# A change to a kernel

A Trainium2 kernel in Tile. Each change is traced through the code before it is run; then its result is given, and at the end why.

## The inputs

From the reference program:

~~~python
kernel_name = 'mk_gnn_resnorm_d1_gnn_r8_99b27d'
_drawn_inputs = setup_inputs
def setup_inputs(seed: int=0):
    np.random.seed(seed)
    _w = jnp.asarray
    def _rec_inputs():
        import jax
        import jax.numpy as jnp
        _gk = jax.random.key(seed)
        x = -0.0003713 + 1 * jax.random.normal(jax.random.fold_in(_gk, 1), (6250, 128), jnp.float32)
        _s = jax.random.randint(jax.random.fold_in(_gk, 2), (100000,), 0, 6250, jnp.int32)
        _d = jax.random.randint(jax.random.fold_in(_gk, 3), (100000,), 0, 6250, jnp.int32)
        _loop = jnp.arange(6250, dtype=jnp.int32)
        src = jnp.concatenate([_s, _d, _loop])
        dst = jnp.concatenate([_d, _s, _loop])
        _o = jnp.argsort(dst, stable=True)
        src = src[_o]
        dst = dst[_o]
        edge_attr_128 = 5.93493e-05 + 1.00006 * jax.random.normal(jax.random.fold_in(_gk, 11), (206250, 128), jnp.float32)
        return (x, src, dst, edge_attr_128)
    x, src, dst, edge_attr_128 = _rec_inputs()
    def _L0_gnn_setup():
        import jax, jax.numpy as jnp
        import numpy as np
        N_NODES = 12500
        N_EDGES = 75000
        HIDDEN = 128
        key = jax.random.key(seed)
        ks = jax.random.split(key, 12)
        s = 0.05
        x = jax.random.normal(ks[0], (N_NODES, HIDDEN), dtype=jnp.float32)
        edge_index = jax.random.randint(ks[1], (2, N_EDGES), 0, N_NODES, dtype=jnp.int64)
        edge_features = jax.random.normal(ks[2], (N_EDGES, HIDDEN), dtype=jnp.float32)
        global_feat = jax.random.normal(ks[3], (1, HIDDEN), dtype=jnp.float32)
        W_c = jax.random.normal(ks[4], (3 * HIDDEN, HIDDEN), dtype=jnp.float32) * s
        b_c = jnp.zeros((HIDDEN,), dtype=jnp.float32)
        W1 = jax.random.normal(ks[5], (HIDDEN, HIDDEN), dtype=jnp.float32) * s
        b1 = jnp.zeros((HIDDEN,), dtype=jnp.float32)
        W2 = jax.random.normal(ks[6], (HIDDEN, HIDDEN), dtype=jnp.float32) * s
        b2 = jnp.zeros((HIDDEN,), dtype=jnp.float32)
        W3 = jax.random.normal(ks[7], (HIDDEN, HIDDEN), dtype=jnp.float32) * s
        b3 = jnp.zeros((HIDDEN,), dtype=jnp.float32)
        return {'x': x, 'edge_index': edge_index, 'edge_features': edge_features, 'global_feat': global_feat, 'W_c': W_c, 'b_c': b_c, 'W1': W1, 'b1': b1, 'W2': W2, 'b2': b2, 'W3': W3, 'b3': b3}
    _L0_gnn_all = _L0_gnn_setup()
    _L0_gnn_in = {k: v for k, v in _L0_gnn_all.items() if k in ('global_feat', 'W_c', 'b_c', 'W1', 'b1', 'W2', 'b2', 'W3', 'b3')}
    del _L0_gnn_all
    return {'x': x, 'src': src, 'dst': dst, 'edge_attr_128': edge_attr_128, 'L0_gnn_global_feat': _L0_gnn_in['global_feat'], 'L0_gnn_W_c': _L0_gnn_in['W_c'], 'L0_gnn_b_c': _L0_gnn_in['b_c'], 'L0_gnn_W1': _L0_gnn_in['W1'], 'L0_gnn_b1': _L0_gnn_in['b1'], 'L0_gnn_W2': _L0_gnn_in['W2'], 'L0_gnn_b2': _L0_gnn_in['b2'], 'L0_gnn_W3': _L0_gnn_in['W3'], 'L0_gnn_b3': _L0_gnn_in['b3']}
def setup_inputs(seed=0):
    import zlib
    import numpy as np
    out = dict(_drawn_inputs(seed))
    spreads = {'L0_gnn_b_c': (0.0, 0.8),
     'L0_gnn_b1': (0.0, 0.8),
     'L0_gnn_b2': (0.0, 0.303),
     'L0_gnn_b3': (0.0, 0.1)}
    factors = {}
    for name, (base, spread) in spreads.items():
        noise = np.random.default_rng([zlib.crc32(name.encode()), seed]).standard_normal(out[name].shape)
        drawn = base * np.exp(spread * noise) if base else spread * noise
        out[name] = jnp.asarray(drawn.astype(out[name].dtype))
    for name, factor in factors.items():
        out[name] = (out[name] * factor).astype(out[name].dtype)
    return out
~~~

## The kernel

This version passes the check below. Lines that stand in the diff are not repeated here, as marked.

~~~python
from contextlib import ExitStack
import concourse.bass as bass
import concourse.tile as tile
from concourse import mybir
from concourse._compat import with_exitstack
F32 = mybir.dt.float32
BF16 = mybir.dt.bfloat16
I32 = mybir.dt.int32
U8 = mybir.dt.uint8
AF = mybir.ActivationFunctionType
ALU = mybir.AluOpType
DVE = mybir.EngineType.DVE
# ... lines 13 to 23 stand in the diff
    tc: tile.TileContext,
    x: bass.AP,
    src: bass.AP,
    edge_attr: bass.AP,
    global_feat: bass.AP,
    w_c: bass.AP,
    b_c: bass.AP,
    w1: bass.AP,
    b1: bass.AP,
    w2: bass.AP,
    b2: bass.AP,
    w3: bass.AP,
    b3: bass.AP,
    out: bass.AP,
):
    nc = tc.nc
    N, D = x.shape
    E = edge_attr.shape[0]
    assert D == P and E >= P
# ... lines 43 to 261 stand in the diff
        away = work.tile([P, 4 * P], F32, name="away")
        nc.scalar.activation(away[:, :w], z_ps[:, :w], AF.Abs, bias=bias)
        nc.scalar.activation(away[:, :w], away[:, :w], AF.Exp, scale=-1.0)
        nc.scalar.activation(away[:, :w], away[:, :w], AF.Ln, bias=ones[:, :1])
        h = work.tile([P, 4 * P], F32, name=name)
        nc.vector.tensor_scalar(h[:, :w], z_ps[:, :w], bias, 0.0, op0=ALU.add, op1=ALU.max)
        nc.vector.tensor_add(h[:, :w], h[:, :w], away[:, :w])
        return h
    def project(wt, rhs, w):
        z_ps = ps.tile([P, 4 * P], F32, name="z_ps", bufs=3)
        nc.tensor.matmul(z_ps[:, :w], wt, rhs, start=True, stop=True)
# ... lines 273 to 278 stand in the diff
                         start=False, stop=True)
        comb = work.tile([P, 4 * P], F32, name="comb")
        nc.scalar.activation(comb[:, :w], comb_ps[:, :w], AF.Identity, bias=c_bias)
        h1 = softplus(project(w_sb["w1"], comb[:, :w], w), cols[:, 1:2], w, "h1")
        h2 = softplus(project(w_sb["w2"], h1[:, :w], w), cols[:, 2:3], w, "h2")
        y = work.tile([P, 4, D], F32, name="y")
        stats = work.tile([P, 4, nc.vector.BN_STATS_DIM], F32, name="stats")
        mv = work.tile([P, 4, nc.vector.BN_AGGR_DIM], F32, name="mv")
        rstd = work.tile([P, 3, 4], F32, name="rstd")
        for q0 in range(0, w, P):
            q, r = q0 // P, min(P, w - q0)
# ... lines 290 to 296 stand in the diff
            if lo == hi:
                continue
            v, g, t = (rstd[:r, i, lo:hi] for i in range(3))
            nc.vector.tensor_scalar(v, mv[:r, lo:hi, 1], EPS, None, op0=ALU.add)
            nc.scalar.activation(g, v, AF.Ln)
            nc.scalar.activation(g, g, AF.Exp, scale=-0.5)
            nc.vector.tensor_mul(t, g, g)
            nc.vector.tensor_mul(t, t, v)
            nc.vector.tensor_scalar(t, t, -0.5, 1.5, op0=ALU.mult, op1=ALU.add)
            nc.vector.tensor_mul(g, g, t)
            for q in range(lo, hi):
                nc.vector.tensor_scalar(y[:r, q, :], y[:r, q, :], mv[:r, q, 0:1],
                                        rstd[:r, 1, q:q + 1], op0=ALU.subtract, op1=ALU.mult)
            m0 = n0 + lo * P
            nc.sync.dma_start(
                out[m0:m0 + (hi - lo) * r, :].rearrange("(b p) d -> p b d", p=r), y[:r, lo:hi, :])
_PRE = "L0_gnn_"
_INS = ["x", "src", "edge_attr_128"] + [
    _PRE + n for n in ("global_feat", "W_c", "b_c", "W1", "b1", "W2", "b2", "W3", "b3")]
def kernel(**inputs):
    import numpy as np
    import concourse.bacc as bacc
    from concourse.bass_utils import run_bass_kernel_spmd
    nc = bacc.Bacc("TRN2", target_bir_lowering=False, num_devices=1)
    arrays, args = {}, []
    for name in _INS:
        a = np.ascontiguousarray(inputs[name])
        arrays[f"in_{name}"] = a
        args.append(nc.dram_tensor(f"in_{name}", a.shape, mybir.dt.from_np(a.dtype),
                                   kind="ExternalInput").ap())
    args.append(nc.dram_tensor("out_0", inputs["x"].shape, F32, kind="ExternalOutput").ap())
    with tile.TileContext(nc) as tc:
        kernel_body(tc, *args)
    r = run_bass_kernel_spmd(nc, [arrays], core_ids=[0])
    return r.results[0]["out_0"]
~~~

## The check

Each version is built for the chip and then run in the instruction-level simulator with its race detector on. The run must end, and the outputs must be finite and agree with the reference within bounds. A version can fail by a data race, a semaphore race, a deadlock, NaN or inf, wrong values, a read of memory that it has not written, or a refusal by the build. The simulator fills memory that was never written with NaN and refuses most reads of bytes that still belong to an earlier tile. Tile gives a tile its slot at its first write; tiles of one tag take their slots in the order in which the code first writes them, while other ready work may be reordered; a deadlock over slots is found when the kernel is built.

## Change 1, to the kernel above

~~~diff
--- before.py
+++ after.py
@@ -13,11 +13,12 @@
 PSUM = bass.MemoryType.PSUM
 P = 128
 LOAD_COLS = 9
-GROUP_COLS = 90
-SUB = 2
-SC = SUB * P
-SC_PER_LOAD = 8
 EPS = 1e-5
+GROUPS = ((64, 1), (192, 2), (384, 2), (384, 2), (288, 2), (144, 2), (92, 1), (64, 1))
+CHUNK_ROWS = 1024
+FILL = 12
+POS_COLS = 8
+ROW_COLS = 64
 @with_exitstack
 def kernel_body(
     ctx: ExitStack,
@@ -43,219 +44,400 @@
     NB = N // P + 1
     T, R = divmod(E, P)
     TC = T + (R > 0)
-    NSC = (E + NB * (SC - 1)) // SC
-    ROWS = NSC * SC
     W = D + 1
+    groups = []
+    c0 = 0
+    for size, sub in GROUPS:
+        c1 = min(TC, c0 + size)
+        if c1 > c0:
+            nsc = ((c1 - c0) * P + NB * (sub * P - 1)) // (sub * P)
+            groups.append((c0, c1, sub, nsc))
+        c0 = c1
+    assert c0 == TC
+    G = len(groups)
+    assert all(nsc * sub * P <= 1 << 16 for _, _, sub, nsc in groups)
+    NSC_MAX = max(g[3] for g in groups)
+    C_MAX = max(g[1] - g[0] for g in groups)
     const = ctx.enter_context(tc.tile_pool(name="const", bufs=1))
-    iota_f = const.tile([P, P], F32, name="iota_f")
-    nc.gpsimd.iota(iota_f, pattern=[[1, P]], base=0, channel_multiplier=0,
+    dram = ctx.enter_context(tc.tile_pool(name="dram", bufs=1, space=bass.MemoryType.DRAM))
+    iota_f = const.tile([P, (G + 1) * P + 1], F32, name="iota_f")
+    nc.gpsimd.iota(iota_f, pattern=[[1, (G + 1) * P + 1]], base=0, channel_multiplier=0,
                    allow_small_or_imprecise_dtypes=True)
     part_f = const.tile([P, 1], F32, name="part_f")
     nc.gpsimd.iota(part_f, pattern=[[0, 1]], base=0, channel_multiplier=1,
                    allow_small_or_imprecise_dtypes=True)
-    ident = const.tile([P, P], F32, name="ident")
-    nc.vector.tensor_scalar(ident, iota_f, part_f, None, op0=ALU.is_equal)
-    after = const.tile([P, P], F32, name="after")
-    nc.vector.tensor_scalar(after, iota_f, part_f, None, op0=ALU.is_gt)
     ones = const.tile([P, P], F32, name="ones")
     nc.vector.memset(ones, 1.0)
-    offs = const.tile([1, NSC], I32, name="offs")
+    ones_h = const.tile([P, P], BF16, name="ones_h")
+    nc.vector.memset(ones_h, 1.0)
+    iota_h = const.tile([P, P], BF16, name="iota_h")
+    nc.vector.tensor_copy(iota_h, iota_f[:, :P])
+    after_h = const.tile([P, P], BF16, name="after_h")
+    nc.vector.tensor_scalar(after_h, iota_f[:, :P], part_f, None, op0=ALU.is_gt)
+    scale_h = const.tile([2, P], BF16, name="scale_h")
+    nc.vector.memset(scale_h, 1.0)
+    nc.vector.memset(scale_h[:1, :], 256.0)
+    ident = const.tile([P, P], F32, name="ident")
+    nc.vector.tensor_scalar(ident, iota_f[:, :P], part_f, None, op0=ALU.is_equal)
     sums_t = const.tile([P, NB * P], F32, name="sums_t")
-    nc.gpsimd.memset(sums_t, 0.0)
+    c_bias = const.tile([P, 1], F32, name="c_bias")
     wc_sb = const.tile([P, 3, D], F32, name="wc_sb")
-    nc.scalar.dma_start(wc_sb, w_c.rearrange("(k p) d -> p k d", p=P))
-    w_sb = {}
-    for name, w in (("w1", w1), ("w2", w2), ("w3", w3)):
-        w_sb[name] = const.tile([P, D], F32, name=f"{name}_sb")
-        nc.scalar.dma_start(w_sb[name], w)
+    w_sb = {n: const.tile([P, D], F32, name=f"{n}_sb") for n in ("w1", "w2", "w3")}
     cols = const.tile([P, 4], F32, name="cols")
-    for i, v in enumerate((b_c, b1, b2, global_feat.rearrange("o d -> (o d)"))):
-        nc.scalar.dma_start(cols[:, i:i + 1], v.rearrange("(p o) -> p o", o=1))
     b3_row = const.tile([1, D], F32, name="b3_row")
-    nc.scalar.dma_start(b3_row, b3.rearrange("(o d) -> o d", o=1))
-    c_bias = const.tile([P, 1], F32, name="c_bias")
-    dram = ctx.enter_context(tc.tile_pool(name="dram", bufs=1, space=bass.MemoryType.DRAM))
-    bucketed = dram.tile([ROWS + NB * SUB * P, W], F32, name="bucketed")
+    x_t = const.tile([P, N], F32, name="x_t")
+    rows_of = [nsc * sub * P for _, _, sub, nsc in groups]
+    place_rows = [rows_of[0]] + [max(rows_of[1 + i::2], default=0) for i in range(2)]
+    places = [dram.tile([r, W], F32, name=f"place{i}") for i, r in enumerate(place_rows) if r]
+    place_of = [0 if g == 0 else 1 + (g - 1) % 2 for g in range(G)]
+    def node_rows_of(pool, engine, n0, n):
+        t = pool.tile([P, 4, D], F32, name="x_sb")
+        if n // P:
+            engine.dma_start(t[:, :n // P, :],
+                             x[n0:n0 + n // P * P, :].rearrange("(b p) d -> p b d", p=P))
+        if n % P:
+            engine.dma_start(t[:n % P, n // P, :], x[n0 + n // P * P:n0 + n, :])
+        return t
     with ExitStack() as phase:
         keep = phase.enter_context(tc.tile_pool(name="keep", bufs=1))
-        scans = phase.enter_context(tc.tile_pool(name="scans", bufs=2))
-        rows_p = phase.enter_context(tc.tile_pool(name="rows", bufs=4))
+        per = phase.enter_context(tc.tile_pool(name="per", bufs=2))
+        hots_p = phase.enter_context(tc.tile_pool(name="in_block", bufs=3))
+        rows_p = phase.enter_context(tc.tile_pool(name="rows", bufs=5))
+        chunks_p = phase.enter_context(tc.tile_pool(name="chunks", bufs=4))
+        hots = phase.enter_context(tc.tile_pool(name="hots", bufs=2))
         ps = phase.enter_context(tc.tile_pool(name="ps", bufs=1, space=PSUM))
         src_i = keep.tile([P, TC], I32, name="src_i")
-        if R:
-            nc.vector.memset(src_i[:, T:TC], 0)
-        nc.sync.dma_start(src_i[:, :T], src[:P * T].rearrange("(p t) -> p t", p=P))
-        if R:
-            nc.sync.dma_start(src_i[:R, T:TC], src[P * T:].rearrange("(p o) -> p o", o=1))
-        ZR = 7
-        zeros = keep.tile([P, ZR * W], F32, name="zeros")
-        nc.gpsimd.memset(zeros, 0.0)
-        tail = (NSC - NB) * SC
-        for r0 in range(tail, ROWS, P * ZR):
-            k = min(ZR, (ROWS - r0) // P)
-            nc.sync.dma_start(
-                bucketed[r0:r0 + P * k, :].rearrange("(p k) c -> p (k c)", p=P),
-                zeros[:, :k * W],
-            )
-        node = keep.tile([P, TC], F32, name="node", tag="t0")
-        wrap = keep.tile([P, TC], F32, name="wrap", tag="t1")
-        nc.vector.tensor_copy(node, src_i)
-        nc.vector.tensor_scalar(wrap, node, 0.0, float(N), op0=ALU.is_lt, op1=ALU.mult)
-        nc.vector.tensor_add(node, node, wrap)
-        nc.vector.tensor_scalar(node, node, -1.0, float(N), op0=ALU.max, op1=ALU.min)
-        nc.vector.tensor_scalar(wrap, node, 0.0, float(N + 1), op0=ALU.is_lt, op1=ALU.mult)
-        nc.vector.tensor_add(src_i, node, wrap)
-        part_i = keep.tile([P, TC], I32, name="part_i", tag="t1")
         block = keep.tile([P, TC], BF16, name="block")
-        nc.vector.tensor_scalar(part_i, src_i, 7, None, op0=ALU.arith_shift_right)
-        nc.vector.tensor_copy(block, part_i)
-        if R:
-            none = keep.tile([P, 1], F32, name="none")
-            nc.vector.tensor_scalar(none, part_f, R - 0.5, 128.0, op0=ALU.is_gt, op1=ALU.mult)
-            nc.vector.tensor_add(block[:, T:TC], block[:, T:TC], none)
-        low_i = keep.tile([P, TC], I32, name="low_i", tag="t0")
         low = keep.tile([P, TC], F32, name="low")
-        nc.vector.tensor_scalar(low_i, src_i, P - 1, None, op0=ALU.bitwise_and)
-        nc.vector.tensor_copy(low, low_i)
-        in_block = keep.tile([P, NB, TC], U8, name="in_block")
-        count = keep.tile([P, NB], F32, name="count")
-        for b in range(NB):
-            nc.vector.tensor_scalar(in_block[:, b, :], block, float(b), None, op0=ALU.is_equal,
-                                    op1=ALU.add, accum_out=count[:, b:b + 1])
-        before_ps = ps.tile([P, NB], F32, name="before_ps")
-        nc.tensor.matmul(before_ps, after, count, start=True, stop=True)
-        total_ps = ps.tile([P, NB], F32, name="total_ps")
-        nc.tensor.matmul(total_ps, ones, count, start=True, stop=True)
-        total = keep.tile([P, NB], F32, name="total")
-        nc.vector.tensor_copy(total, total_ps)
-        size_i = keep.tile([P, NB], I32, name="size_i")
-        nc.vector.tensor_scalar(size_i, total, float(SC - 1), None, op0=ALU.add)
-        nc.vector.tensor_scalar(size_i, size_i, SC.bit_length() - 1, None,
-                                op0=ALU.arith_shift_right)
-        size = keep.tile([P, NB], F32, name="size")
-        nc.vector.tensor_copy(size, size_i)
-        end = keep.tile([P, NB], F32, name="end")
-        nc.vector.tensor_tensor_scan(end, ones[:, :NB], size, 0.0, op0=ALU.mult, op1=ALU.add)
-        start = keep.tile([P, NB], F32, name="start")
-        nc.vector.tensor_sub(start, end, size)
-        nc.vector.tensor_scalar(start, start, float(SC), None, op0=ALU.mult)
-        base = keep.tile([P, NB], F32, name="base")
-        nc.vector.scalar_tensor_tensor(base, start, -1.0, before_ps, op0=ALU.add, op1=ALU.add)
-        pad_f = keep.tile([P, NB, SUB], F32, name="pad_f")
-        pad_end = keep.tile([P, NB], F32, name="pad_end")
-        over = keep.tile([P, NB, SUB], F32, name="over")
-        spare = keep.tile([P, NB, SUB], F32, name="spare")
-        pad_i = keep.tile([P, NB, SUB], I32, name="pad_i")
-        nc.gpsimd.iota(spare, pattern=[[SUB * P, NB], [P, SUB]], base=ROWS, channel_multiplier=1,
-                       allow_small_or_imprecise_dtypes=True)
-        nc.vector.tensor_add(pad_end, start, total)
-        for k in range(SUB):
-            nc.vector.tensor_scalar(pad_f[:, :, k], pad_end, part_f, float(k * P),
-                                    op0=ALU.add, op1=ALU.add)
-            nc.vector.scalar_tensor_tensor(over[:, :, k], end, float(SC), pad_f[:, :, k],
-                                           op0=ALU.mult, op1=ALU.is_le)
-        nc.vector.tensor_sub(spare, spare, pad_f)
-        nc.vector.tensor_mul(spare, spare, over)
-        nc.vector.tensor_add(pad_i, pad_f, spare)
-        end_ps = ps.tile([NB, P], F32, name="end_ps")
-        nc.tensor.transpose(end_ps, end, ident)
-        end_t = keep.tile([NB, 1], F32, name="end_t")
-        nc.vector.tensor_copy(end_t, end_ps[:, :1])
-        chunk_f = keep.tile([NB, NSC], F32, name="chunk_f")
-        nc.gpsimd.iota(chunk_f, pattern=[[1, NSC]], base=0, channel_multiplier=0,
-                       allow_small_or_imprecise_dtypes=True)
-        nc.vector.tensor_scalar(chunk_f, chunk_f, end_t, None, op0=ALU.is_ge)
-        for c0 in range(0, NSC, 512):
-            c1 = min(NSC, c0 + 512)
-            ended = ps.tile([1, 512], F32, name="ended", bufs=2)
-            nc.tensor.matmul(ended[:, :c1 - c0], ones[:NB, :1], chunk_f[:, c0:c1],
-                             start=True, stop=True)
-            nc.vector.tensor_scalar(offs[:, c0:c1], ended[:, :c1 - c0], float(NB - 1), float(P),
-                                    op0=ALU.min, op1=ALU.mult)
-        def scatter(rows, index):
-            s = nc.gpsimd.indirect_dma_start(
-                out=bucketed[:, :], out_offset=bass.IndirectOffsetOnAxis(ap=index, axis=0),
-                in_=rows, in_offset=None)
-            tc.declare_no_dep(s.ins, group="scatter", reason="no two edges have one position")
-            tc.add_to_no_dep_group("scatter", s.ins)
-        for b in range(NB):
-            for k in range(SUB):
-                scatter(zeros[:, :W], pad_i[:, b, k:k + 1])
-        pos_f = keep.tile([P, TC], F32, name="pos_f", tag="t0")
-        nc.vector.memset(pos_f, 0.0)
-        pos = keep.tile([P, TC], I32, name="pos", tag="t1")
-        last = None
-        g0 = 0
-        while g0 < TC:
-            g1 = min(TC, g0 + GROUP_COLS)
-            if TC - g1 <= 1:
-                g1 = TC
-            n = g1 - g0
-            scan = scans.tile([P, NB, GROUP_COLS + 1], F32, name="scan")
-            for b in range(NB):
-                first = base[:, b:b + 1] if last is None else last[0][:, b, last[1] - 1:last[1]]
-                nc.vector.tensor_tensor_scan(scan[:, b, :n], ones[:, :n], in_block[:, b, g0:g1],
-                                             first, op0=ALU.mult, op1=ALU.add)
-                nc.vector.copy_predicated(pos_f[:, g0:g1], in_block[:, b, g0:g1], scan[:, b, :n])
-            last = (scan, n)
-            nc.vector.tensor_copy(pos[:, g0:g1], pos_f[:, g0:g1])
-            for c0 in range(g0, min(g1, T), LOAD_COLS):
-                k = min(LOAD_COLS, min(g1, T) - c0)
-                rows = rows_p.tile([P, LOAD_COLS, W], F32, name="rows")
+        chunk_i = keep.tile([NB, NSC_MAX], F32, name="chunk_i")
+        fill = keep.tile([P, FILL * W], F32, name="fill")
+        def node_codes(c0, c1):
+            n = c1 - c0
+            part = src_i[:, c0:c1]
+            node = per.tile([P, C_MAX], F32, name="node", bufs=1)[:, :n]
+            wrap = per.tile([P, C_MAX], F32, name="wrap", bufs=1)[:, :n]
+            nc.vector.tensor_copy(node, part)
+            nc.vector.tensor_scalar(wrap, node, 0.0, float(N), op0=ALU.is_lt, op1=ALU.mult)
+            nc.vector.tensor_add(node, node, wrap)
+            nc.vector.tensor_scalar(node, node, -1.0, float(N), op0=ALU.max, op1=ALU.min)
+            nc.vector.tensor_scalar(wrap, node, 0.0, float(N + 1), op0=ALU.is_lt, op1=ALU.mult)
+            nc.vector.tensor_add(part, node, wrap)
+            part_i = wrap.bitcast(I32)
+            nc.vector.tensor_scalar(part_i, part, 7, None, op0=ALU.arith_shift_right)
+            nc.vector.tensor_copy(block[:, c0:c1], part_i)
+            if R and c1 == TC:
+                none = keep.tile([P, 1], F32, name="none")
+                nc.vector.tensor_scalar(none, part_f, R - 0.5, 128.0, op0=ALU.is_gt, op1=ALU.mult)
+                nc.vector.tensor_add(block[:, T:TC], block[:, T:TC], none)
+            low_i = node.bitcast(I32)
+            nc.vector.tensor_scalar(low_i, part, P - 1, None, op0=ALU.bitwise_and)
+            nc.vector.tensor_copy(low[:, c0:c1], low_i)
+            for g, (a, b, _, _) in enumerate(groups):
+                a, b = max(a, c0), min(b, c1)
+                if a < b:
+                    nc.vector.tensor_scalar(low[:, a:b], low[:, a:b], float(1 + P * g), None,
+                                            op0=ALU.add)
+        def fill_rows(place, r0, r1):
+            for r in range(r0, r1, P * FILL):
+                k = min(FILL, (r1 - r) // P)
                 nc.sync.dma_start(
+                    places[place][r:r + P * k, :].rearrange("(p k) c -> p (k c)", p=P),
+                    fill[:, :k * W])
+        offs_of, pos_of = {}, {}
+        def positions(g):
+            c0, c1, sub, nsc = groups[g]
+            sc = sub * P
+            steps = []
+            parts = [(a, min(c1, a + P)) for a in range(c0, c1, P)]
+            in_block, n_sb, gb_row = {}, {}, {}
+            n_all = per.tile([P, 4, NB], BF16, name="n_all")
+            pos = per.tile([P, C_MAX], I32, name="pos")
+            pos_of[g] = pos
+            got = {}
+            def count(k):
+                a, b = parts[k]
+                n = b - a
+                ib = hots_p.tile([P, P, NB], BF16, name="ib")
+                in_block[k] = ib
+                nc.vector.tensor_tensor(
+                    ib[:, :n, :], block[:, a:b].unsqueeze(2).to_broadcast([P, n, NB]),
+                    iota_h[:, :NB].unsqueeze(1).to_broadcast([P, n, NB]), op=ALU.is_equal)
+            def count2(k):
+                n = parts[k][1] - parts[k][0]
+                n_ps = ps.tile([P, NB], F32, name="n_ps")
+                for b in range(NB):
+                    nc.tensor.matmul(n_ps[:n, b:b + 1], in_block[k][:, :n, b], ones_h[:, :1],
+                                     start=True, stop=True)
+                nc.scalar.copy(n_all[:n, k, :], n_ps[:n, :])
+            def totals():
+                small = ps.tile([P, 4, P], F32, name="small")
+                for k, (a, b) in enumerate(parts):
+                    nc.tensor.matmul(small[:, 0, :NB], ones_h[:b - a, :], n_all[:b - a, k, :],
+                                     start=(k == 0), stop=(k == len(parts) - 1))
+                size_i = per.tile([P, NB], I32, name="size_i")
+                size = per.tile([P, NB], F32, name="size")
+                end = per.tile([P, NB], F32, name="end")
+                start = per.tile([P, NB], F32, name="start")
+                nc.vector.tensor_scalar(size_i, small[:, 0, :NB], float(sc - 1), None, op0=ALU.add)
+                nc.vector.tensor_scalar(size_i, size_i, sc.bit_length() - 1, None,
+                                        op0=ALU.arith_shift_right)
+                nc.vector.tensor_copy(size, size_i)
+                nc.vector.tensor_tensor_scan(end, ones[:, :NB], size, 0.0,
+                                             op0=ALU.mult, op1=ALU.add)
+                nc.vector.tensor_sub(start, end, size)
+                nc.vector.tensor_scalar(start, start, float(sc), None, op0=ALU.mult)
+                got["start"], got["end"] = start, end
+            def before(k):
+                a, b = parts[k]
+                n = b - a
+                small = ps.tile([P, 4, P], F32, name="small")
+                for q in range(k):
+                    m = parts[q][1] - parts[q][0]
+                    nc.tensor.matmul(small[:n, 0, :NB], ones_h[:m, :n], n_all[:m, q, :],
+                                     start=(q == 0), stop=False)
+                nc.tensor.matmul(small[:n, 0, :NB], after_h[:n, :n], n_all[:n, k, :],
+                                 start=(k == 0), stop=True)
+                gb = per.tile([P, NB], I32, name="gb")
+                nc.vector.tensor_add(gb[:n, :], small[:n, 0, :NB], got["start"][:n, :])
+                half = per.tile([P, 2, NB], I32, name="half")
+                nc.vector.tensor_scalar(half[:n, 0], gb[:n, :], 8, None,
+                                        op0=ALU.arith_shift_right)
+                nc.vector.tensor_scalar(half[:n, 1], gb[:n, :], 255, None, op0=ALU.bitwise_and)
+                half_h = per.tile([P, 2, NB], BF16, name="half_h")
+                nc.vector.tensor_copy(half_h[:n], half[:n])
+                got[k] = half_h
+            def one_row(k, r0):
+                r1 = min(parts[k][1] - parts[k][0], r0 + ROW_COLS)
+                row = per.tile([2, ROW_COLS * NB], BF16, name="gb_row")
+                gb_row[k, r0] = row
+                for h in range(2):
+                    nc.sync.dma_start(row[h:h + 1, :(r1 - r0) * NB], got[k][r0:r1, h, :])
+            def place(k, j0, j1):
+                a, b = parts[k]
+                m = j1 - j0
+                pr = ps.tile([P, 512], F32, name="pr", bufs=2)
+                ib = in_block[k][:, j0:j1, :].rearrange("p g b -> p (g b)")
+                nc.tensor.matmul(pr[:, :m * NB], after_h, ib, start=True, stop=False)
+                r0 = j0 // ROW_COLS * ROW_COLS
+                nc.tensor.matmul(pr[:, :m * NB], scale_h,
+                                 gb_row[k, r0][:, (j0 - r0) * NB:(j1 - r0) * NB],
+                                 start=False, stop=True)
+                got[k, j0] = pr
+            def place2(k, j0, j1):
+                a, b = parts[k]
+                m = j1 - j0
+                pr = got.pop((k, j0))
+                ib = in_block[k][:, j0:j1, :].rearrange("p g b -> p (g b)")
+                at = per.tile([P, POS_COLS * NB], F32, name="at")
+                nc.vector.tensor_mul(at[:, :m * NB], pr[:, :m * NB], ib)
+                with nc.allow_low_precision("whole numbers below 2^24"):
+                    nc.vector.tensor_reduce(
+                        pos[:, a - c0 + j0:a - c0 + j1],
+                        at[:, :m * NB].rearrange("p (g b) -> p g b", b=NB),
+                        axis=mybir.AxisListType.X, op=ALU.add)
+            def chunk_map():
+                small = ps.tile([P, 4, P], F32, name="small")
+                end_t = per.tile([NB, 1], F32, name="end_t")
+                nc.tensor.transpose(small[:NB, 0, :], got["end"], ident)
+                nc.vector.tensor_copy(end_t, small[:NB, 0, :1])
+                ended = per.tile([NB, NSC_MAX], F32, name="ended")
+                nc.vector.tensor_scalar(ended[:, :nsc], chunk_i[:, :nsc], end_t, None,
+                                        op0=ALU.is_ge)
+                offs = per.tile([1, NSC_MAX], I32, name="offs")
+                offs_of[g] = offs
+                flat = ps.tile([P, 4, P], F32, name="small").rearrange("p a b -> p (a b)")
+                nc.tensor.matmul(flat[:1, :nsc], ones[:NB, :1], ended[:, :nsc],
+                                 start=True, stop=True)
+                nc.vector.tensor_scalar(offs[:, :nsc], flat[:1, :nsc], float(NB - 1), float(P),
+                                        op0=ALU.min, op1=ALU.mult)
+            for k in range(len(parts)):
+                steps.append(lambda k=k: count(k))
+                if k:
+                    steps.append(lambda k=k: count2(k - 1))
+            steps.append(lambda: count2(len(parts) - 1))
+            steps.append(totals)
+            todo = []
+            halves = [(k, r0) for k, (a, b) in enumerate(parts)
+                      for r0 in range(0, b - a, ROW_COLS)]
+            steps.append(lambda: before(0))
+            steps.append(lambda: one_row(*halves[0]))
+            for h, (k, r0) in enumerate(halves):
+                if h + 1 < len(halves):
+                    if halves[h + 1][0] != k:
+                        steps.append(lambda k=k: before(k + 1))
+                    steps.append(lambda h=h: one_row(*halves[h + 1]))
+                r1 = min(parts[k][1] - parts[k][0], r0 + ROW_COLS)
+                for j0 in range(r0, r1, POS_COLS):
+                    j1 = min(r1, j0 + POS_COLS)
+                    steps.append(lambda k=k, j0=j0, j1=j1: place(k, j0, j1))
+                    if todo:
+                        steps.append(todo.pop())
+                    todo.append(lambda k=k, j0=j0, j1=j1: place2(k, j0, j1))
+            steps.append(todo.pop())
+            steps.append(chunk_map)
+            return steps
+        def reduce_steps(g):
+            c0, c1, sub, nsc = groups[g]
+            per_load = CHUNK_ROWS // (sub * P)
+            src_rows = places[place_of[g]]
+            code = iota_f[:, 1 + P * g:1 + P * (g + 1)]
+            loads = [(s, min(per_load, nsc - s)) for s in range(0, nsc, per_load)]
+            chunks, hot_of = {}, {}
+            def load(i):
+                s, k = loads[i]
+                t = chunks_p.tile([P, CHUNK_ROWS // P, W], F32, name="chunks")
+                chunks[i] = t
+                nc.sync.dma_start(
+                    t[:, :k * sub].rearrange("p (s j) c -> p s (j c)", j=sub),
+                    src_rows[s * sub * P:(s + k) * sub * P, :].rearrange(
+                        "(s p j) c -> p s (j c)", p=P, j=sub))
+            def match(i):
+                s, k = loads[i]
+                m = k * sub
+                hot = hots.tile([P, CHUNK_ROWS // P, P], F32, name="hot")
+                hot_of[i] = hot
+                nc.vector.tensor_tensor(
+                    hot[:, :m], chunks[i][:, :m, D:W].to_broadcast([P, m, P]),
+                    code.unsqueeze(1).to_broadcast([P, m, P]), op=ALU.is_equal)
+            def total(i):
+                s0, k = loads[i]
+                _, at = nc.values_load_multi_w_load_instructions(
+                    offs_of[g][:, s0:s0 + k], engines=[DVE], min_val=0, max_val=(NB - 1) * P,
+                    skip_runtime_bounds_check_because="it is held under the last block")
+                t, hot = chunks.pop(i), hot_of.pop(i)
+                for s in range(k):
+                    part = ps.tile([P, P], F32, name="part", bufs=3)
+                    for j in range(sub):
+                        nc.tensor.matmul(part, t[:, s * sub + j, :D], hot[:, s * sub + j],
+                                         start=(j == 0), stop=(j == sub - 1))
+                    here = sums_t[:, bass.ds(at[s], P)]
+                    nc.vector.tensor_add(here, here, part)
+            steps = []
+            n = len(loads)
+            for i in range(min(2, n)):
+                steps.append(lambda i=i: load(i))
+            for i in range(n + 1):
+                def one(i=i):
+                    if i + 2 < n:
+                        load(i + 2)
+                    if i < n:
+                        match(i)
+                    if i:
+                        total(i - 1)
+                steps.append(one)
+            return steps
+        def node_rows():
+            steps = []
+            def bias():
+                small = ps.tile([P, 4, P], F32, name="turned")
+                nc.tensor.matmul(small[:, 0, :1], wc_sb[:, 2, :], cols[:, 3:4],
+                                 start=True, stop=True)
+                nc.vector.tensor_add(c_bias, small[:, 0, :1], cols[:, 0:1])
+            def turn(b0):
+                n0, n1 = b0 * P, min(N, (b0 + 4) * P)
+                x_sb = node_rows_of(per, nc.sync, n0, n1 - n0)
+                turned = ps.tile([P, 4, P], F32, name="turned")
+                for b in range(b0, -(-n1 // P)):
+                    r = min(P, N - b * P)
+                    nc.tensor.transpose(turned[:, b - b0, :r], x_sb[:r, b - b0, :], ident[:r, :r])
+                nc.scalar.copy(x_t[:, n0:n1], turned.rearrange("p b n -> p (b n)")[:, :n1 - n0])
+            steps.append(bias)
+            for b0 in range(0, -(-N // P), 4):
+                steps.append(lambda b0=b0: turn(b0))
+            return steps
+        pieces = []
+        for g, (a, b, _, _) in enumerate(groups):
+            for c in range(a, min(b, T), LOAD_COLS):
+                pieces.append((g, c, min(LOAD_COLS, min(b, T) - c), P))
+            if R and b == TC:
+                pieces.append((g, T, 1, R))
+        rows_at = {}
+        def load_rows(i):
+            if i >= len(pieces):
+                return
+            g, c, k, r = pieces[i]
+            rows = rows_p.tile([P, LOAD_COLS, W], F32, name="rows")
+            rows_at[i] = rows
+            if r == P:
+                nc.scalar.dma_start(
                     rows[:, :k, :D],
-                    edge_attr[:P * T, :].rearrange("(p t) d -> p t d", p=P)[:, c0:c0 + k, :])
-                nc.scalar.copy(rows[:, :k, D:W], low[:, c0:c0 + k].unsqueeze(2))
-                for j in range(k):
-                    scatter(rows[:, j, :], pos[:, c0 + j:c0 + j + 1])
-            g0 = g1
-        if R:
-            rows = rows_p.tile([P, LOAD_COLS, W], F32, name="rows")
-            nc.sync.dma_start(rows[:R, 0, :D], edge_attr[P * T:, :])
-            nc.scalar.copy(rows[:R, 0, D:W], low[:R, T:TC])
-            scatter(rows[:R, 0, :], pos[:R, T:TC])
-    xs = ctx.enter_context(tc.tile_pool(name="xs", bufs=1))
-    x_sb = xs.tile([P, NB, D], F32, name="x_sb")
-    nc.scalar.dma_start(x_sb[:, :N // P, :], x[:N // P * P, :].rearrange("(b p) d -> p b d", p=P))
-    if N % P:
-        nc.scalar.dma_start(x_sb[:N % P, N // P, :], x[N // P * P:, :])
-    x_t = xs.tile([P, N], F32, name="x_t")
-    with ExitStack() as phase:
-        chunks_p = phase.enter_context(tc.tile_pool(name="chunks", bufs=4))
-        hots = phase.enter_context(tc.tile_pool(name="hots", bufs=6))
-        ps = phase.enter_context(tc.tile_pool(name="ps", bufs=4, space=PSUM))
-        ps_x = phase.enter_context(tc.tile_pool(name="ps_x", bufs=2, space=PSUM))
-        bias_ps = ps_x.tile([P, 4, P], F32, name="turned")
-        nc.tensor.matmul(bias_ps[:, 0, :1], wc_sb[:, 2, :], cols[:, 3:4], start=True, stop=True)
-        nc.vector.tensor_add(c_bias, bias_ps[:, 0, :1], cols[:, 0:1])
-        for b0 in range(0, NB, 4):
-            n0, n1 = b0 * P, min(N, (b0 + 4) * P)
-            if n0 >= n1:
-                break
-            turned = ps_x.tile([P, 4, P], F32, name="turned")
-            for b in range(b0, -(-n1 // P)):
-                r = min(P, N - b * P)
-                nc.tensor.transpose(turned[:, b - b0, :r], x_sb[:r, b, :], ident[:r, :r])
-            nc.scalar.copy(x_t[:, n0:n1], turned.rearrange("p b n -> p (b n)")[:, :n1 - n0])
-        for s0 in range(0, NSC, SC_PER_LOAD):
-            k = min(SC_PER_LOAD, NSC - s0)
-            chunks = chunks_p.tile([P, SC_PER_LOAD, SUB, W], F32, name="chunks")
-            nc.sync.dma_start(
-                chunks[:, :k].rearrange("p s j c -> p s (j c)"),
-                bucketed[s0 * SC:(s0 + k) * SC, :].rearrange("(s p j) c -> p s (j c)", p=P, j=SUB))
-            _, at = nc.values_load_multi_w_load_instructions(
-                offs[:, s0:s0 + k], engines=[DVE], min_val=0, max_val=(NB - 1) * P,
-                skip_runtime_bounds_check_because="it is held under the last block on the chip")
-            for s in range(k):
-                part = ps.tile([P, P], F32, name="part")
-                for j in range(SUB):
-                    hot = hots.tile([P, P], F32, name="hot")
-                    nc.vector.tensor_scalar(hot, iota_f, chunks[:, s, j, D:W], None,
-                                            op0=ALU.is_equal)
-                    nc.tensor.matmul(part, chunks[:, s, j, :D], hot,
-                                     start=(j == 0), stop=(j == SUB - 1))
-                here = sums_t[:, bass.ds(at[s], P)]
-                nc.vector.tensor_add(here, here, part)
+                    edge_attr[:P * T, :].rearrange("(p t) d -> p t d", p=P)[:, c:c + k, :])
+            else:
+                nc.scalar.dma_start(rows[:r, 0, :D], edge_attr[P * T:, :])
+        def code_rows(i):
+            if i >= len(pieces):
+                return
+            g, c, k, r = pieces[i]
+            nc.scalar.copy(rows_at[i][:r, :k, D:W], low[:r, c:c + k].unsqueeze(2))
+        def scatter_rows(i):
+            g, c, k, r = pieces[i]
+            rows = rows_at.pop(i)
+            dst = places[place_of[g]][:rows_of[g], :]
+            for j in range(k):
+                at = pos_of[g][:r, c - groups[g][0] + j:c - groups[g][0] + j + 1]
+                s = nc.gpsimd.indirect_dma_start(
+                    out=dst, out_offset=bass.IndirectOffsetOnAxis(ap=at, axis=0),
+                    in_=rows[:r, j, :], in_offset=None)
+                tc.declare_no_dep(s.ins, group="scatter",
+                                  reason="no two edges of a group have one position")
+                tc.add_to_no_dep_group("scatter", s.ins)
+        ET = mybir.EngineType
+        with tc.manual_schedule(engines={ET.PE, ET.DVE, ET.Activation, ET.SP}):
+            if R:
+                nc.vector.memset(src_i[:, T:TC], 0)
+            nc.vector.memset(fill, -1.0)
+            c1 = groups[0][1]
+            by_part = src[:P * T].rearrange("(p t) -> p t", p=P)
+            nc.scalar.dma_start(src_i[:, :c1], by_part[:, :c1])
+            nc.scalar.dma_start(src_i[:, c1:T], by_part[:, c1:])
+            if R:
+                nc.scalar.dma_start(src_i[:R, T:TC], src[P * T:].rearrange("(p o) -> p o", o=1))
+            fill_rows(0, 0, rows_of[0])
+            nc.gpsimd.iota(chunk_i, pattern=[[1, NSC_MAX]], base=0, channel_multiplier=0,
+                           allow_small_or_imprecise_dtypes=True)
+            nc.gpsimd.memset(sums_t, 0.0)
+            for i in range(3):
+                load_rows(i)
+            node_codes(0, c1)
+            for i in range(2):
+                code_rows(i)
+            for step in positions(0):
+                step()
+            if G > 1:
+                fill_rows(1, 0, rows_of[1])
+            nc.scalar.dma_start(wc_sb, w_c.rearrange("(k p) d -> p k d", p=P))
+            for name, w in (("w1", w1), ("w2", w2), ("w3", w3)):
+                nc.scalar.dma_start(w_sb[name], w)
+            for i, v in enumerate((b_c, b1, b2, global_feat.rearrange("o d -> (o d)"))):
+                nc.scalar.dma_start(cols[:, i:i + 1], v.rearrange("(p o) -> p o", o=1))
+            nc.scalar.dma_start(b3_row, b3.rearrange("(o d) -> o d", o=1))
+            for a, b, _, _ in groups[1:]:
+                node_codes(a, b)
+            i = 0
+            for g in range(G):
+                mine = [q for q in range(len(pieces)) if pieces[q][0] == g]
+                prep = positions(g + 1) if g + 1 < G else []
+                sums = reduce_steps(g - 1) if g else []
+                other = node_rows() if g == min(2, G - 1) else []
+                if g == 0 and G > 2:
+                    fill_rows(1, rows_of[1], place_rows[1])
+                if g == 1 and G > 2:
+                    fill_rows(2, 0, place_rows[2])
+                done = [0, 0, 0]
+                for q in mine:
+                    load_rows(i + 3)
+                    code_rows(i + 2)
+                    scatter_rows(i)
+                    i += 1
+                    share = (q - mine[0] + 1) / len(mine)
+                    for w, (todo, s) in enumerate(((prep, min(1.0, share * 1.15)), (sums, share),
+                                                   (other, share))):
+                        upto = int(round(len(todo) * s))
+                        for step in todo[done[w]:upto]:
+                            step()
+                        done[w] = upto
+            for step in reduce_steps(G - 1):
+                step()
     work = ctx.enter_context(tc.tile_pool(name="work", bufs=2))
     ps = ctx.enter_context(tc.tile_pool(name="ps_mlp", bufs=2, space=PSUM))
     def softplus(z_ps, bias, w, name):
@@ -273,6 +455,7 @@
         return z_ps
     for n0 in range(0, N, 4 * P):
         w = min(4 * P, N - n0)
+        x_sb = node_rows_of(work, nc.scalar, n0, w)
         comb_ps = ps.tile([P, 4 * P], F32, name="comb_ps")
         nc.tensor.matmul(comb_ps[:, :w], wc_sb[:, 0, :], x_t[:, n0:n0 + w], start=True, stop=False)
         nc.tensor.matmul(comb_ps[:, :w], wc_sb[:, 1, :], sums_t[:, n0:n0 + w],
@@ -290,7 +473,7 @@
             y_ps = ps.tile([P, D], F32, name="y_ps")
             nc.tensor.matmul(y_ps[:r, :], h2[:, q0:q0 + r], w_sb["w3"], start=True, stop=False)
             nc.tensor.matmul(y_ps[:r, :], ones[:1, :r], b3_row, start=False, stop=True)
-            nc.vector.tensor_add(y[:r, q, :], y_ps[:r, :], x_sb[:r, n0 // P + q, :])
+            nc.vector.tensor_add(y[:r, q, :], y_ps[:r, :], x_sb[:r, q, :])
             nc.vector.bn_stats(stats[:r, q, :], y[:r, q, :])
             nc.vector.bn_aggr(mv[:r, q, :], stats[:r, q, :])
         for lo, hi, r in ((0, w // P, P), (w // P, -(-w // P), w % P)):
~~~

### Trace

1. The hunks in order.
- Constants: `GROUPS`, `CHUNK_ROWS`, `FILL`, `POS_COLS` and `ROW_COLS` replace `GROUP_COLS`, `SUB`, `SC` and `SC_PER_LOAD`.
- Set-up: eight edge groups, three DRAM tiles `place0..2`, bf16 constants, and `x_t` moved to `const`.
- Phase: new pools `per`, `in_block`, `rows`, `chunks`, `hots`, `ps`. The step lists `positions`, `reduce_steps` and `node_rows` are interleaved under `tc.manual_schedule` for PE, DVE, Activation and SP.
- Tail: `x_sb` is reloaded per 512 nodes, and its index becomes `q`.

2. Sizes. N = 6250 gives NB = 49. E = 206250 gives T = 1611, R = 42, TC = 1612. The group sizes add up to 64+192+384+384+288+144+92+64 = 1612, so `assert c0 == TC` holds. The nsc values are 112, 144, 240, 240, 192, 120, 140, 112. The largest group has 240·256 = 61440 rows, under 65536. `place_rows` is 14336, 61440, 61440. All of these are consistent.

3. PSUM in the phase: `n_ps` 1 bank, `small` 1, `pr` 2, `part` 3, `turned` 1, which is 8 of 8. A `pr` use is 8·49 = 392 fp32 columns, inside one bank. It fits exactly.

4. SBUF per partition, roughly: `const` 60.4 kB (`sums_t` 25088, `x_t` 25000, `iota_f` 4612), `keep` 23.3 kB, `per` 34.2 kB (`gb_row` 2·6272), `ib` 3·12544 = 37.6 kB, `rows` 23.4 kB, `chunks` 16.5 kB, `hot` 8.2 kB. The sum is near 203.6 kB. The Trainium skill's SBUF page leaves about 208 KiB, or 212992 bytes, usable, so about 9 kB remain.

5. Values. Is a position right? `after_h` holds 1 where column > partition, so the first matmul in `place` counts earlier partitions in one column. `gb` holds each block's start plus the counts of earlier columns. It is split by `arith_shift_right` 8 and `bitwise_and` 255, both halves exact in bf16, and rejoined by `scale_h` = (256, 1). The product with `ib` leaves one term per edge, which `tensor_reduce` keeps. Positions come out exact.

6. Do stale rows in a reused place count? `low` gains `1 + P*g`, and `code = iota_f[:, 1 + P * g:...]` matches only that group's codes. `fill` is -1.0, which matches none, and the fills cover the full `place_rows`. No NaN reaches `part` from there.

7. Do the tiles of each tag fit their buffers, with DVE, PE, ACT and SP held in code order?
- `ib`, 3 slots: 384 columns give 3 parts, and all are finished before the next `positions`.
- `pr`, 2 slots: `place(j1)`, then `place2(j0)`, then `place(j2)`. Two are live at most.
- `gb_row`, 2 slots: `one_row(h+1)` comes before half h's places, and half h-1 is already consumed.
- `half_h`, 2 slots: `before(2)` comes after every read of `got[0]`.
- `chunks`, 4 slots: loads run two ahead, so about three are live. `hot`, 2 slots: `match(i)` before `total(i-1)`, two live.
- `rows`, 5 slots: `load_rows(i+3)` comes before `scatter_rows(i)`, four live.
- `pos`, 2 slots: during loop g, `pos` of g is read and that of g+1 is written. The scatters of g-1 are earlier in code.

8. `offs` remains. It is `per.tile([1, NSC_MAX], I32, name="offs")`, with the pool's `bufs=2` and no override. It is written in `chunk_map`, the last step of `positions(g)`, and read in `total` through `offs_of[g][:, s0:s0 + k]`. In loop g, `prep = positions(g + 1)` writes `offs` of g+1, while `sums = reduce_steps(g - 1)` reads `offs` of g-1. `offs` of g must still survive until loop g+1. Does the last read of `offs` g-1 come before the write of `offs` g+1?

9. Loop g = 1 by hand. `mine` has ⌈192/9⌉ = 22 pieces. `positions(2)` has 3 `count`, 3 `count2`, 1 `totals`, 3 `before`, 6 `one_row`, 48 `place`, 48 `place2` and 1 `chunk_map`: 113 steps. `reduce_steps(0)` has `per_load` = 1024/128 = 8 and 112/8 = 14 loads, hence 2 + 15 = 17 steps.
- First piece: share 1/22, prep to round(113·0.0523) = 6, sums to round(0.77) = 1.
- Piece 11: share 0.5, prep to 65, sums to round(8.5) = 8.
- Piece 19: share 0.8636, prep to round(113·0.9932) = 112, sums to round(14.68) = 15.
- Piece 20: share 0.9091, and `min(1.0, share * 1.15)` = 1.0, so prep goes to 113 and `chunk_map` of group 2 is issued. Sums stand at round(15.45) = 15.
- Still to issue are steps 15 and 16, which are `one(13)` and `one(14)`. They call `total(12)` and `total(13)`, and both read `offs` of group 0.

10. So at the write of `offs` 2, `offs` 0 has two later reads, and `offs` 1, written at the end of loop 0's prep, is read only in loop 2. Three tiles are live on two slots. The write is `nc.vector.tensor_scalar(offs[:, :nsc], ...)` on DVE. The reads come from `values_load_multi_w_load_instructions(..., engines=[DVE], ...)`, also on DVE. With DVE in `manual_schedule`, the write stands in front of the loads in one stream. It waits for the release of `offs` 0, which waits for loads behind it. That is a cycle.

11. Could something else break the cycle? The factor 1.15 deliberately finishes prep early, and prep is also first in the inner tuple, so every later loop has the same overlap. Loop 0 has no sums and passes. The first collision is therefore `offs` of group 2. The body of `manual_schedule` is not printed. Only if it allowed the later DVE loads to move ahead of the write would the order resolve.

12. Remaining places.
- `ended` and `end_t` are used only inside `chunk_map`; `start` and `end` live within one `positions`. All are closed by the two slots.
- `small` has one slot. In `chunk_map` the copy to `end_t` precedes the second `small`, so it closes.
- Place reuse: `reduce_steps(1)` loads in loop 2, and group 3 scatters into the same `place1` in loop 3. The accesses sit in program order on one tile, and the declared no-dep group covers scatters only.
- Tail: `x_sb` has one write per `n0`, and index `q` matches its four blocks. For w = 106 at the end, `n // P` is 0 and the single partial load covers `t[:106, 0]`. That is fine.

13. Weighing. Arithmetic, PSUM and SBUF space close. The one fault found is slot exhaustion on `offs`: two buffers, three overlapping lifetimes, with writer and releasing readers on the same fixed-order engine. It does not depend on the data and would be met while the kernel is built, before any simulation. The forecast is a deadlock over the slots of tag `offs`.

Verdict before the run: it deadlocks (chance of passing: 12 in 100).

### Result

The version deadlocked.

~~~text
DeadlockException: Deadlock detected!
Tile offs_2657 (needed by I-2660, InstTensorScalarPtr from kernel.py::251) is waiting for a slot of tag 'offs' (without tag= or offset=, a tile's tag is its name) of pool 'per' (bufs=2); all of that tag's slots are held by offs_288, offs_944.
Tile part_2719 (needed by I-2720, InstMatmult from kernel.py::311) is waiting for a slot of tag 'part' (without tag= or offset=, a tile's tag is its name) of pool 'ps' (bufs=3); all of that tag's slots are held by part_2710, part_2713, part_2716.
If the tiles on a line above must be live at the same time, raise bufs= for their tag or give some of them another tag.
  line 511, in kernel: with tile.TileContext(nc) as tc:
~~~

## Trying a fix

Step 10 found it: `offs_2657` of group 2 needs a slot, while `offs_288` and `offs_944`, groups 0 and 1, hold both (`bufs=2`). `part_2719` is downstream: the additions releasing `part_2710`, `part_2713` and `part_2716` stand behind that write on DVE. Three `offs` slots are needed.

~~~diff
--- before.py
+++ after.py
@@ -244,5 +244,5 @@
                 nc.vector.tensor_scalar(ended[:, :nsc], chunk_i[:, :nsc], end_t, None,
                                         op0=ALU.is_ge)
-                offs = per.tile([1, NSC_MAX], I32, name="offs")
+                offs = per.tile([1, NSC_MAX], I32, name="offs", bufs=3)
                 offs_of[g] = offs
                 flat = ps.tile([P, 4, P], F32, name="small").rearrange("p a b -> p (a b)")
~~~

Three slots hold groups g-1, g and g+1. Group g+2 takes the slot of g-1, whose reads end with loop g, so the cycle closes for all eight groups. The third slot costs 960 bytes of about 9 kB free. `chunks` peaks at four live tiles on four slots, which fits. The remaining risk is a fault hidden behind the deadlock, in DRAM place reuse or register loads; the recount found none. Chance of passing: 84 in 100.

The patched version passed the check.

The pass confirms that the build's deadlock is gone and that no second fault shows in the check; the patched version was not run on a chip. The patch cures the fault for the check: a third slot keeps the overlap of three groups, adds no order and gives up 960 bytes per partition. The four live `chunks` tiles on four slots leave no room for a longer run ahead, but nothing there needs mending. The forecast's "so the cycle closes for all eight groups" is worded wrongly: with three slots no cycle forms, because the reads of the tile that must be released stand in front of the write that takes its slot.

## Why change 1 failed

The rule that decides comes from the message: a new tile waits until a slot of its tag is released. If the releasing reads stand behind that write in one fixed engine order, the wait never ends. Before the change, `offs` was a single `const` tile, filled for the whole edge list before the reduce phase read it, so no later write took its slot.

On a chip. The build stops while the instructions are being ordered, so no program exists and nothing reaches a chip.

The trace in hindsight. Steps 8 to 10 decided it, and the recount in step 9 holds.

Step 11 is false in "every later loop has the same overlap": loop 7 has no prep, since `positions(g + 1) if g + 1 < G else []` gives an empty list, so of the later loops it covers only 2 to 6. Step 7 is off in "about three are live" for `chunks`: at `load(i + 2)` four tiles are live, i-1 to i+2, because `total(i - 1)` comes after it in `one(i)`; the four slots just hold them. Step 1 is wrong to list `rows`, `chunks`, `hots` and `ps` as new pools: pools of those names stood in the old phases, and only `per` and `in_block` are new.

Step 11 also left open whether `manual_schedule`, whose body is not printed, would let the DVE loads move ahead of the write; the deadlock settles that they did not. The patched version passed with the other pools unchanged, which supports the closures of steps 3, 4 and 7 for that run.

To carry over. When steps of several groups are interleaved, count for each tag, at each first write, the earlier tiles whose last use cannot run before that write, for instance because it stands behind it on an engine of fixed order. That count must be smaller than `bufs`. Look above all where one list runs ahead of the list that does the reading.
